# A change to a kernel

A Trainium2 kernel in raw Bass. Each change is traced through the code before it is run; then its result is given, and at the end why.

## The inputs

From the reference program:

~~~python
kernel_name = 'mk_gps_d2_gnn_r32_3c14df'
~~~

The reference program's inputs, by name, type and shape:

~~~text
x: float32 [3125, 256]
src: int32 [50000]
dst: int32 [50000]
L0_gnn_W: float32 [256, 256]
L0_gnn_att_src: float32 [256]
L0_gnn_att_dst: float32 [256]
L0_gnn_bias: float32 [256]
L0_gnn_W_ih: float32 [1024, 256]
L0_gnn_W_hh: float32 [1024, 256]
L0_mix_w_qkv: float32 [256, 768]
L0_mix_b_qkv: float32 [768]
L0_mix_kln_g: float32 [32]
L0_mix_kln_b: float32 [32]
L0_mix_vln_g: float32 [32]
L0_mix_vln_b: float32 [32]
L0_mix_w1: float32 [256, 256]
L0_mix_b1: float32 [256]
L0_mix_w2: float32 [256, 256]
L0_mix_b2: float32 [256]
L0_ffn_gate_w: float32 [256, 8]
L0_ffn_gate_b: float32 [8]
L0_ffn_W1: float32 [8, 256, 512]
L0_ffn_b1: float32 [8, 512]
L0_ffn_W2: float32 [8, 512, 256]
L0_ffn_b2: float32 [8, 256]
L1_gnn_W: float32 [256, 256]
L1_gnn_attn_l: float32 [8, 32]
L1_gnn_attn_r: float32 [8, 32]
L1_mix_Wqkv: float32 [256, 768]
L1_mix_Wproj: float32 [256, 256]
L1_mix_bproj: float32 [256]
L1_mix_ln_g: float32 [256]
L1_mix_ln_b: float32 [256]
L1_mix_Wg1: float32 [256, 64]
L1_mix_bg1: float32 [64]
L1_mix_Wg2: float32 [64, 256]
L1_mix_bg2: float32 [256]
L1_ffn_Wg: float32 [256, 8]
L1_ffn_bg: float32 [8]
L1_ffn_W1: float32 [8, 256, 512]
L1_ffn_b1: float32 [8, 512]
L1_ffn_W2: float32 [8, 512, 256]
L1_ffn_b2: float32 [8, 256]
~~~

## The kernel

This version passes the check below. Parts that the changes do not touch are left out, as marked.

~~~python
from contextlib import ExitStack
import concourse.bass as bass
from concourse import mybir
F32 = mybir.dt.float32
BF16 = mybir.dt.bfloat16
I32 = mybir.dt.int32
I16 = mybir.dt.int16
ALU = mybir.AluOpType
ACT = mybir.ActivationFunctionType
AX = mybir.AxisListType
MAX = bass.bass_isa.ReduceOp.max
N, E = 3125, 50000
P, NT = 125, 25
D = 256
KD = D // 128
HEADS, HC = 8, 32
NE, HID = 8, 512
# ... lines 18 to 25 left out
BW = 4
# ... lines 27 to 31 left out
ROWS = 128
NB = (2 * N + NE * (ROWS - 1)) // ROWS
EC = E // P
class Chain:
    def __init__(self, eng, sem, per):
        self.eng, self.sem, self.per = eng, sem, per
        self.base, self.n = 0, 0
    def step(self, t):
        self.base, self.n = t * self.per, 0
    def link(self, ins):
        ins.then_inc(self.sem, 1)
        self.n += 1
        self.eng.wait_ge(self.sem, self.base + self.n)
    def close(self):
        assert self.n == self.per, self.n
class Stage(ExitStack):
    def __init__(self, nc):
        super().__init__()
        self.nc, self.sems = nc, []
    def sem(self, name):
        self.sems.append(self.nc.alloc_semaphore(name))
        return self.sems[-1]
    def __exit__(self, *error):
        super().__exit__(*error)
        if not error[0]:
            self.nc.clear_and_free_semaphores(self.sems)
            self.nc.all_engine_barrier()
class Memory:
    pass
def table_width(H):
    return D + 2 if H == 1 else D + H
def tile_cols(t):
    return bass.ds(t * P, P)
def valid(t):
    return not isinstance(t, int) or 0 <= t < NT
def pipelined(eng, body, lag, slots=2):
    first = 1 + (lag + 1) // 2 if slots == 2 else -(-(lag + 2) // slots)
    for t in range(slots * first):
        body(t, t % slots)
    with eng.Fori(first, NT // slots) as b:
        for u in range(slots):
            body(b * slots + u, u)
    for t in range(NT // slots * slots, NT + lag):
        body(t, t % slots)
def wait_count(eng, sem, value):
    if not isinstance(value, int) or value > 0:
        eng.wait_ge(sem, value)
def row_of(t3, t):
    return t3[:, bass.ds(t, 1), :].rearrange("p a d -> p (a d)")
def by_feature(bank):
    return bank[:, 0:KD * 128].rearrange("p (k n) -> p k n", k=KD)[:, :, 0:P]
# ... lines 83 to 89 left out
    c.link(pool.affine_select(out=m.before[:, :], in_=m.before[:, :], pattern=[[1, P]],
                              compare_op=ALU.is_ge, fill=0.0, base=-1, channel_multiplier=-1))
    c.link(pool.memset(m.headmask[:, :], 1.0))
    hm = m.headmask[:, :].rearrange("p (g c) -> p g c", c=HC)
    c.link(pool.affine_select(out=hm, in_=hm, pattern=[[-HC, 4], [0, HC]], compare_op=ALU.is_ge,
                              fill=0.0, base=0, channel_multiplier=1))
    c.link(pool.affine_select(out=hm, in_=hm, pattern=[[HC, 4], [0, HC]], compare_op=ALU.is_ge,
                              fill=0.0, base=HC - 1, channel_multiplier=-1))
# ... lines 98 to 103 left out
def edge_tables(nc, m, src, dst, x, w):
    C = 5
    SPLIT = 14
    with Stage(nc) as c:
        def sb(n, s, d=F32):
            return c.enter_context(nc.sbuf_tensor(n, s, d))
        def sem(n):
            return c.sem(n)
# ... lines 112 to 117 left out
        first = sb("edge_first", [128, NT + 1])
# ... lines 119 to 134 left out
        half = sb("edge_half", [P, NT])
        bits = sb("edge_bits", [P, NT], I32)
        other = sb("edge_other", [P, NT])
        shifted = sb("edge_shifted", [P, NT])
        loaded, chain, counted, summed = sem("edge_loaded"), sem("edge_chain"), sem("edge_counted"), sem("edge_summed")
        joined, stored, setup, tabled, turned = sem("edge_joined"), sem("edge_stored"), sem("edge_setup"), sem("edge_tabled"), sem("edge_turned")
        rows_set, last_set = sem("edge_rows_set"), sem("edge_last_set")
        node_in, flipped, node_kept, meaned, counts_out, const_set = [
            sem("edge_" + n) for n in ("node_in", "flipped", "node_kept", "meaned", "counts_out", "const_set")]
        ident_set, bias_set, ones_set, signed = [sem("edge_" + n) for n in ("ident_set", "bias_set", "ones_set", "signed")]
        x_in = [sem(f"edge_x_in{i}") for i in range(NT // C)]
        x_rows = x.rearrange("(t p) d -> p t d", p=P)
        with nc.Block() as block:
# ... lines 148 to 160 left out
            def _(sp):
# ... lines 162 to 170 left out
                sp.dma_start(m.edges[E:E + PAD, :].rearrange("(p c) x -> p c x", p=128), pad[:, :, :]).then_inc(stored, 16)
                sp.wait_ge(stored, 48)
            @block.gpsimd
            def _(pool):
                pool.memset(next_first[:, :], N).then_inc(last_set, 1)
# ... lines 176 to 185 left out
            def _(v):
# ... lines 187 to 198 left out
                v.memset(cnt[:, 0:1], 0.0).then_inc(counted, 1)
# ... lines 200 to 203 left out
                v.tensor_scalar(cnt[:, SPLIT:NT + 1], cnt[:, SPLIT:NT + 1], -0.5, 0.5 * EC, ALU.mult, ALU.add).then_inc(counted, 1)
                for b in range(KD):
                    v.wait_ge(flipped, b + 1)
                    v.tensor_copy(m.nodew[:, b, :], m.bank[2 + b][:, 0:D + 2]).then_inc(node_kept, 1)
                for i in range(NT // C):
                    v.wait_ge(x_in[i], 32)
                    for t in range(i * C, (i + 1) * C):
# ... lines 211 to 217 stand in the diff
                k.link(v.tensor_copy(unordered[:, :], m.bank[0][0:1, 64:66]))
                v.wait_ge(setup, 4)
                k.link(v.tensor_copy(start_i[:, :], first[:, 0:NT]))
                k.link(v.tensor_scalar(start_i[:, :], start_i[:, :], 9, None, ALU.arith_shift_right))
                k.link(v.tensor_copy(start[:, :], start_i[:, :]))
# ... lines 223 to 234 left out
                v.wait_ge(turned, 1)
                v.tensor_copy(m.steps[:, :, :].rearrange("o x g -> o (x g)"), m.bank[1][0:1, 0:512]).then_inc(rows_set, 1)
            @block.tensor
            def _(pe):
# ... lines 239 to 247 left out
                pe.wait_ge(ones_set, 1)
                pe.wait_ge(counted, 2)
# ... lines 250 to 254 left out
                ins.then_inc(turned, 1)
        order_edges(nc, m, c, unordered, pairs, dstf, first)
def order_edges(nc, m, c, unordered, pairs, dstf, first):
    def sb(n, s, d=F32):
        return c.enter_context(nc.sbuf_tensor("order_" + n, s, d))
# ... lines 260 to 267 left out
    low_set, chain, owned, ranked, placed, moved, gone, go = [
        c.sem("order_" + n) for n in ("low_set", "chain", "owned", "ranked", "placed", "moved", "gone", "go")]
    def flags(eng):
        _, r = nc.values_load_multi_w_load_instructions(unordered[0:1, 0:2], engines=[eng.engine], min_val=0, max_val=P)
        return r[0] + r[1]
    with nc.Block() as block:
# ... lines 274 to 287 left out
        def _(v):
            with v.If(flags(v) > 0):
                k = Chain(v, chain, 8)
                v.wait_ge(low_set, 1)
                v.tensor_copy(front[:, :], first[0:P, 0:NT]).then_inc(low_set, 1)
                v.wait_ge(low_set, 2)
                with v.Fori(0, EC) as i:
                    k.step(i)
                    k.link(v.tensor_scalar(reached[:, :], low[:, :], dstf[:, bass.ds(i, 1)], None, ALU.is_le))
# ... lines 297 to 305 left out
                    k.link(v.tensor_copy(pair[:, :], pairs[:, bass.ds(i, 1), :].rearrange("p a x -> p (a x)")))
                    v.sem_inc(placed, 1)
                    k.close()
        @block.tensor
        def _(pe):
            with pe.If(flags(pe) > 0):
                with pe.Fori(0, EC) as i:
# ... lines 313 to 320 stand in the diff
    k.link(v.tensor_scalar(half, half, 0.5, None, ALU.mult))
    k.link(v.tensor_tensor(half, half, half, ALU.mult))
    k.link(v.tensor_tensor(other, stats[:, :, 2], stats[:, :, 5], ALU.add))
    k.link(v.scalar_tensor_tensor(var, other, 1.0 / D, half, ALU.mult, ALU.add))
def normalise(nc, m, tag):
    with Stage(nc) as c:
        half, other, shifted = [c.enter_context(nc.sbuf_tensor(tag + n, [P, NT], F32)) for n in ("_half", "_other", "_shifted")]
        bits = c.enter_context(nc.sbuf_tensor(tag + "_bits", [P, NT], I32))
        meaned, rooted = c.sem(tag + "_meaned"), c.sem(tag + "_rooted")
# ... lines 330 to 336 stand in the diff
        return c.enter_context(nc.sbuf_tensor(n, s, F32))
    m.nodew = sb("w0_node", [128, KD, D + 2])
    m.gatew = sb("w0_gates", [128, KD, 3 * D])
    m.gbias = sb("w0_gbias", [P, D])
# ... lines 341 to 359 left out
    for x, n in enumerate(("g", "b")):
        for h in range(4):
            jobs.append((m.kgb[h * HC:(h + 1) * HC, x:x + 1], w["L0_mix_kln_" + n].rearrange("(c o) -> c o", o=1)))
        jobs.append((m.vgb[:, x, :].rearrange("p (h c) -> p h c", c=HC),
                     w["L0_mix_vln_" + n].rearrange("(o c) -> o c", o=1).to_broadcast([4, HC]).partition_broadcast(128)))
    return jobs + [(m.w1[:, :, :], w["L0_mix_w1"].rearrange("(k p) d -> p k d", p=128)),
                   (m.w2[:, :, :], w["L0_mix_w2"].rearrange("(k p) d -> p k d", p=128)),
                   (m.b1[:, :], w["L0_mix_b1"].rearrange("(k p) -> p k", p=128)),
                   (m.b2[:, :], w["L0_mix_b2"].partition_broadcast(P)),
                   (gn[:, 0:2, :], w["L0_gnn_W_ih"][0:D, :].rearrange("(k p) d -> p k d", p=128)),
# ... lines 370 to 502 stand in the diff
    LOAD = 8
    LATE = 4
    with Stage(nc) as c:
        def sb(n, s, d=F32):
            return c.enter_context(nc.sbuf_tensor(tag + n, s, d))
        def sem(n):
            return c.sem(tag + n)
        rows = sb("_rows", [128, R, BW, W])
# ... lines 511 to 515 left out
        if H == 1:
            wts = sb("_wts", [128, 2, BW, 1])
            won = sb("_won", [128, 2, BW, P])
            ident = sb("_ident", [128, 128], BF16)
# ... lines 520 to 527 left out
        landed, freed, split, split_chain, marked, turned, kept, scored, zchain, zed, exped, weighed, summed, added = [
            sem(n) for n in ("_landed", "_freed", "_split", "_split_chain", "_marked", "_turned", "_kept", "_scored", "_zchain", "_zed",
# ... lines 530 to 540 left out
        def valid(p):
            return 0 <= p < STEPS
        def column(eng, kind, top):
            held = {}
            def of(i):
                lo = i // LOAD * LOAD
# ... lines 547 to 554 left out
        with nc.Block() as block:
            @block.sync
            def _(sp):
                done = summed if H == 1 else weighed
                last_of = column(sp, DONE, STEPS)
                for q in range(NBLK):
                    last = last_of(q - LATE) if 0 <= q - LATE < NBLK - R else None
                    sp.wait_ge(gathered[q % R], (q // R + 1) * (16 * BW))
                    sp.sem_inc(landed, 1)
                    if last is not None:
                        sp.wait_ge(done, last)
                        sp.sem_inc(freed, 1)
            @block.gpsimd
            def _(pool):
                for q in range(NBLK):
                    if q == R:
                        bounds.gpsimd(pool)
                    if q >= R:
                        pool.wait_ge(freed, q - R + 1)
                    for w in range(BW):
                        at = (q * BW + w) * 2
                        pool.indirect_dma_start(rows[:, q % R, w, :], None, m.table[H],
                                                bass.IndirectOffsetOnAxis(ap=m.eall[:, at:at + 1], axis=0)).then_inc(gathered[q % R], 16)
# ... lines 578 to 676 left out
                def add(p):
                    v.wait_ge(summed, p + 1)
                    v.wait_ge(own_in, min(p + 1, NT))
                    if p > 0:
                        v.wait_ge(added, p)
                    acc = row_of(m.acc[:, :, 0:W], tile_of(p))
                    v.tensor_tensor(acc, acc, sum_banks[p % 2][0:P, 0:W], ALU.add).then_inc(added, 1)
# ... lines 684 to 729 left out
        def sb(n, s):
            return c.enter_context(nc.sbuf_tensor("cell_" + n, s, F32))
        def sem(n):
            return c.sem("cell_" + n)
# ... lines 734 to 740 left out
        inv, agged, tanhed, turned, kept, gated, acted = sem("inv"), sem("agged"), sem("tanhed"), sem("turned"), sem("kept"), sem("gated"), sem("acted")
# ... lines 742 to 807 left out
def experts(nc, m, tag, gw, gb, W1, b1, W2, b2, weighted, jobs, out):
    B, C = 5, 5
    NC = 2 * NT
    SX, SW, SY = 4, 4, 4
    normalise(nc, m, tag + "_ln")
    with Stage(nc) as c:
        def sb(n, s, d=F32):
            return c.enter_context(nc.sbuf_tensor(tag + n, s, d))
        def sem(n):
            return c.sem(tag + n)
        gws = sb("_gws", [128, KD, NE])
        gbs = sb("_gbs", [P, NE])
        shift = sb("_shift", [P, NT])
        xst = sb("_xst", [128, 2, KD, P])
# ... lines 822 to 836 left out
        part = sb("_part", [P, NT, NE])
# ... lines 838 to 841 left out
        first = sb("_first", [128, NE])
# ... lines 843 to 847 left out
        lo = sb("_lo", [P, NC])
        hi = sb("_hi", [P, NC])
# ... lines 850 to 873 left out
        def halves(u, x):
            at = (u % 2 * 2 + x) * C
            return w2_rows[0:P, at:at + C, :]
        loaded, w2_in, b2_in, b1_in, jobs_in, rows_stored, out_stored = [
            sem(n) for n in ("_loaded", "_w2_in", "_b2_in", "_b1_in", "_jobs_in", "_rows_stored", "_out_stored")]
        chain, numbered, normed, turned, staged, logged, kept = [
            sem(n) for n in ("_chain", "_numbered", "_normed", "_turned", "_staged", "_logged", "_kept")]
# ... lines 881 to 886 left out
        yy_in = [sem(f"_yy_in{s}") for s in range(2)]
        flipped, flat, hidden, bent, made, summed, halved, used = [
# ... lines 889 to 896 left out
        with nc.Block() as block:
            @block.sync
            def _(sp):
# ... lines 900 to 904 left out
                for i in range(0, NT, C):
                    sp.wait_ge(normed, i + C)
                    copy_rows(sp, m.xrows.rearrange("(t p) d -> p t d", p=P)[:, i:i + C, :], m.acc[:, i:i + C, 0:D], rows_stored)
# ... lines 908 to 910 left out
                for j in range(NB):
                    s = j % SW
                    if s == 0:
                        e = experts_of(sp, j, SW)
                    if j >= SW:
                        sp.wait_ge(bent, j - SW + 1)
                    sp.dma_start(w1[:, s, :, :], W1[bass.ds(e[s], 1), :, :].rearrange("a (k p) h -> p (a k) h", p=128)).then_inc(w_in[s], 16)
# ... lines 918 to 930 stand in the diff
                    sp.wait_ge(used, NT)
                    copy_rows(sp, out.rearrange("(t p) d -> p t d", p=P)[:, NT - C:NT, :], m.xs[:, NT - C:NT, :], out_stored)
                    sp.wait_ge(out_stored, 32 * (NT // C))
            @block.gpsimd
            def _(pool):
# ... lines 936 to 945 left out
                pool.iota(spare[:, :], pattern=[[ROWS, NB]], base=2 * N + 1, channel_multiplier=1,
                          allow_small_or_imprecise_dtypes=True).then_inc(numbered, 1)
                pool.memset(zero[:, :], 0.0).then_inc(numbered, 1)
                def gather(j):
                    if j >= SX:
                        pool.wait_ge(flipped, j - SX + 1)
                    pool.indirect_dma_start(xb[:, j % SX, :], None, m.xrows,
                                            bass.IndirectOffsetOnAxis(ap=src_i[:, j:j + 1], axis=0)).then_inc(x_in[j % SX], 16)
# ... lines 954 to 966 left out
            def _(pe):
                def turn(t):
                    pe.wait_ge(normed, t + 1)
                    if t >= 2:
                        pe.wait_ge(staged, t - 1)
                    for k in range(KD):
                        ins = pe.transpose(m.bank[t % 2][:, k * 128:k * 128 + P], m.acc[:, t, k * 128:(k + 1) * 128], m.ident[0:P, 0:P])
                    ins.then_inc(turned, 1)
# ... lines 975 to 982 left out
                def rank(i):
                    pe.wait_ge(masked, i + 1)
                    at = both[:, i * B:(i + 1) * B, :].rearrange("p t e -> p (t e)")
# ... lines 986 to 1065 left out
            def _(v):
# ... lines 1067 to 1069 left out
                def norm(t):
                    v.tensor_scalar(m.acc[:, t, 0:D], row_of(m.xs, t), m.rstd[:, t:t + 1], shift[:, t:t + 1],
                                    ALU.mult, ALU.add).then_inc(normed, 1)
# ... lines 1073 to 1140 left out
                for g in range(NC // C):
                    s = g % 2
                    at = slice(g * C, (g + 1) * C)
# ... lines 1144 to 1149 left out
                    v.tensor_tensor(hot_lo[:, s, :, :], lane[:, :].unsqueeze(1).to_broadcast([P, C, 128]),
                                    lo[:, at].unsqueeze(2).to_broadcast([P, C, 128]), ALU.is_equal).then_inc(hot, 1)
# ... lines 1152 to 1172 left out
                def finish(j, e):
                    v.wait_ge(made, j + 1)
                    if j >= SY:
                        v.wait_ge(y_out[j % SY], 16 * (j // SY))
                    v.tensor_tensor(y[:, j % SY, :], out_banks[j % 2][:, 0:D], b2s[:, bass.ds(e, 1), :].rearrange("p a d -> p (a d)"),
                                    ALU.add).then_inc(summed, 1)
                v.wait_ge(b2_in, 16)
                for j in range(NB + 2):
                    if j < NB:
                        lay(j)
                    if j >= 2:
# ... lines 1184 to 1214 stand in the diff
    m.lngT = sb("w1_lng", [128, KD])
    m.lnbT = sb("w1_lnb", [128, KD])
    al = m.al = sb("w1_attn", [128, 2, D])
    jobs = [(m.nodew[:, :, 0:D], w["L1_gnn_W"].rearrange("(k p) d -> p k d", p=128)),
            (al[:, 0, :], w["L1_gnn_attn_l"].rearrange("h c -> (h c)").partition_broadcast(128)),
            (al[:, 1, :], w["L1_gnn_attn_r"].rearrange("h c -> (h c)").partition_broadcast(128)),
# ... lines 1221 to 1247 stand in the diff
    W = D + 2
    C = 5
    with Stage(nc) as c:
        def sb(n, s):
            return c.enter_context(nc.sbuf_tensor("nt0_" + n, s, F32))
        def sem(n):
            return c.sem("nt0_" + n)
        shift = sb("shift", [P, NT])
        xn = sb("xn", [P, 4, D])
        chain, normed, added, turned, staged, rowed, row_kept, moved, ones_set, stored, edges_in = [
            sem(n) for n in ("chain", "normed", "added", "turned", "staged", "rowed", "row_kept", "moved", "ones_set", "stored", "edges_in")]
        table = m.table[1].rearrange("(t p) w -> p t w", p=P)
        with nc.Block() as block:
            @block.vector
            def _(v):
                v.scalar_tensor_tensor(shift[:, :], m.mean[:, :], -1.0, m.rstd[:, :], ALU.mult, ALU.mult).then_inc(chain, 1)
                v.wait_ge(chain, 1)
                def give(i):
                    v.wait_ge(row_kept, (i + 1) * C)
                    v.tensor_copy(m.adm[:, i * C:(i + 1) * C, 0:1], m.acc[:, i * C:(i + 1) * C, D + 1:D + 2]).then_inc(moved, 1)
                    v.wait_ge(moved, i + 1)
                    v.memset(m.acc[:, i * C:(i + 1) * C, D + 1:D + 2], 1.0).then_inc(ones_set, 1)
                for t in range(NT):
                    if t >= 4:
                        v.wait_ge(turned, t - 3)
                        v.wait_ge(added, t - 3)
                    v.tensor_scalar(xn[:, t % 4, :], m.xs[:, t, :], m.rstd[:, t:t + 1], shift[:, t:t + 1],
                                    ALU.mult, ALU.add).then_inc(normed, 1)
                    if t >= C and t % C == 4:
                        give(t // C - 1)
                    if t >= 1:
                        v.wait_ge(normed, t)
                        v.tensor_tensor(m.xs[:, t - 1, :], m.xs[:, t - 1, :], xn[:, (t - 1) % 4, :], ALU.add).then_inc(added, 1)
                v.wait_ge(normed, NT)
                v.tensor_tensor(m.xs[:, NT - 1, :], m.xs[:, NT - 1, :], xn[:, (NT - 1) % 4, :], ALU.add).then_inc(added, 1)
# ... lines 1283 to 1286 left out
            def _(a):
                for t in range(NT + 2):
                    if t < NT:
                        a.wait_ge(turned, t + 1)
                        a.activation(m.xT[:, :, tile_cols(t)], by_feature(m.bank[t % 2]), ACT.Copy).then_inc(staged, 1)
                    if t >= 2:
                        a.wait_ge(rowed, t - 1)
                        a.activation(m.acc[:, t - 2, 0:W], m.bank[2 + t % 2][0:P, 0:W], ACT.Copy).then_inc(row_kept, 1)
# ... lines 1295 to 1313 left out
            def _(sp):
                sp.dma_start(m.eall[:, :].rearrange("p (q x) -> p q x", x=2 * BW),
                             m.edges[0:NBLK * BLOCK, :].rearrange("(q p w) x -> p q (w x)", p=128, w=BW)).then_inc(edges_in, 16)
                for to, of in jobs:
                    sp.dma_start(to, of).then_inc(jobs_in, 16)
                for i in range(NT // C):
                    sp.wait_ge(ones_set, i + 1)
                    copy_rows(sp, table[:, i * C:(i + 1) * C, :], m.acc[:, i * C:(i + 1) * C, 0:table_width(1)], stored)
                sp.wait_ge(stored, 32 * (NT // C))
class Mix0:
    G = 2 * HEADS
    NUM, DEN = 9, 5
    B = 5
    KV = 8
    W = 129
    KEYS = 4
# ... lines 1330 to 1333 left out
    def __init__(self, nc, m, c, weights_in, loads):
        def sb(n, s, d=F32):
            return c.enter_context(nc.sbuf_tensor("mix0_" + n, s, d))
# ... lines 1337 to 1339 left out
        self.var = sb("var", [P, 2, self.B, self.G])
        self.rs = sb("rs", [P, 2, self.B, self.G])
        self.bits = sb("bits", [P, self.B, self.G], I32)
        self.part = sb("part", [P, self.B, self.G])
# ... lines 1344 to 1362 left out
        first = self.KEYS + (self.B - 1) * self.NUM // self.DEN + 5
# ... lines 1364 to 1369 left out
        m, kv, W = self.m, self.kv, self.W
# ... lines 1371 to 1469 left out
        for late, lo, hi in ((22, 0, self.BENT), (34, self.BENT, NT)):
# ... lines 1471 to 1547 left out
        var, rs, part = self.var[:, b % 2, :, :], self.rs[:, b % 2, :, :], self.part[:, :, :]
# ... lines 1549 to 1563 left out
        gain, shift = [m.vgb[:, x, :].unsqueeze(1).to_broadcast([128, KD, 128]) for x in range(2)]
# ... lines 1565 to 1576 left out
class Mix1:
    KEYS = 2
# ... lines 1579 to 1582 left out
    B = 5
    def __init__(self, nc, m, c):
        def sb(n, s, d=F32):
            return c.enter_context(nc.sbuf_tensor("mix1_" + n, s, d))
# ... lines 1587 to 1592 left out
        self.part = sb("part", [128, KD, NT])
        self.den = sb("den", [128, KD])
        self.zeros = sb("zeros", [P, 128])
        self.bias = sb("bias", [128, KD])
# ... lines 1597 to 1735 left out
        def sb(n, s):
            return c.enter_context(nc.sbuf_tensor("fin1_" + n, s, F32))
        def sem(n):
            return c.sem("fin1_" + n)
        rden = sb("rden", [P, NT, HEADS])
        e = sb("e", [P, 4, D])
        chain, inverted, scaled, lowered, exped, lifted, added = [
            sem(n) for n in ("chain", "inverted", "scaled", "lowered", "exped", "lifted", "added")]
        with nc.Block() as block:
            @block.gpsimd
            def _(pool):
                pool.wait_ge(inverted, 1)
                for t in range(NT):
                    o = m.acc[:, t, 0:D].rearrange("p (h c) -> p h c", c=HC)
                    pool.tensor_tensor(o, o, rden[:, t, :].unsqueeze(2).to_broadcast([P, HEADS, HC]), ALU.mult).then_inc(scaled, 1)
            @block.scalar
            def _(a):
                for t in range(NT + 1):
                    if t < NT:
                        a.wait_ge(scaled, t + 1)
                        if t >= 4:
                            a.wait_ge(lifted, t - 3)
                        a.activation(e[:, t % 4, :], m.acc[:, t, 0:D], ACT.Relu, scale=-1.0).then_inc(lowered, 1)
                    if t >= 1:
                        a.wait_ge(lowered, t)
                        a.activation(e[:, (t - 1) % 4, :], e[:, (t - 1) % 4, :], ACT.Exp, scale=-1.0).then_inc(exped, 1)
# ... lines 1762 to 1776 left out
def copy_rows(eng, to, of, sem):
    eng.dma_start(to[0:112], of[0:112]).then_inc(sem, 16)
    eng.dma_start(to[112:P], of[112:P]).then_inc(sem, 16)
def root_of(v, k, root, shifted, var, bits, part):
    k.link(v.tensor_scalar(shifted, var, EPS, None, ALU.add))
    k.link(v.tensor_scalar(bits, shifted.bitcast(I32), 1, None, ALU.arith_shift_right))
    k.link(v.tensor_scalar(root.bitcast(I32), bits, -1.0, float(0x5F3759DF), ALU.mult, ALU.add))
    for _ in range(3):
        k.link(v.scalar_tensor_tensor(part, shifted, -0.5, root, ALU.mult, ALU.mult))
        k.link(v.tensor_tensor(part, part, root, ALU.mult))
        k.link(v.scalar_tensor_tensor(root, part, 1.5, root, ALU.add, ALU.mult))
class Bounds:
    def __init__(self, nc, m, c, tag, H, rooms):
        def sb(n, s, d=F32):
            return c.enter_context(nc.sbuf_tensor(tag + "_b" + n, s, d))
        def sem(n):
            return c.sem(tag + "_b" + n)
# ... lines 1794 to 1799 left out
        W = table_width(H)
        self.nc, self.m, self.H = nc, m, H
# ... lines 1802 to 1819 left out
            sem(n) for n in ("_chain", "_ended", "_crossed", "_toped", "_spreaded", "_far_set", "_link_up", "_hot", "_turned", "_fetched",
                             "_widened", "_spread", "_bound", "_go")]
    def flag(self, eng):
        _, r = self.nc.values_load_multi_w_load_instructions(self.far[0:1, 0:1], engines=[eng.engine], min_val=0, max_val=1)
# ... lines 1824 to 1835 left out
        m, H, one, wide = self.m, self.H, self.one, self.wide
# ... lines 1837 to 1853 left out
        nc, m, H = self.nc, self.m, self.H
# ... lines 1855 to 1876 left out
        nc, m, H = self.nc, self.m, self.H
# ... lines 1878 to 1915 left out
def program(nc, w, out):
    m = Memory()
    m.edges = nc.dram_tensor("edge_list", [E + PAD, 2], I32).ap()
    m.table = {H: nc.dram_tensor(f"table{H}", [N, table_width(H)], F32).ap() for H in (1, HEADS)}
    m.xrows = nc.dram_tensor("xrows", [N, D], F32).ap()
    m.yrows = nc.dram_tensor("yrows", [2 * N + NB * ROWS, D], F32).ap()
    with ExitStack() as c:
        c.enter_context(nc.allow_non_contiguous_dma(reason="biases of a few hundred elements, one per partition"))
        def sb(n, s, d=F32):
            return c.enter_context(nc.sbuf_tensor(n, s, d))
        m.bank = [c.enter_context(nc.psum_tensor(f"bank{i}", [128, 512], F32)) for i in range(8)]
        m.ident = sb("ident", [128, 128])
        m.ones = sb("ones", [128, 128])
        m.before = sb("before", [P, P])
# ... lines 1930 to 1932 left out
        m.xs = sb("xs", [P, NT, D])
        m.xT = sb("xT", [128, KD, N])
        m.acc = sb("acc", [P, NT, D + HEADS])
        m.adm = sb("adm", [P, NT, 2 * HEADS])
        m.mean = sb("mean", [P, NT])
        m.rstd = sb("rstd", [P, NT])
        m.var = sb("var", [P, NT])
        m.stats = sb("stats", [P, NT, 6])
        m.steps = sb("steps", [1, 4, 128], I32)
        m.kv = sb("kv", [128, KD, 128])
        m.cw = sb("cw", [P, 2, NT])
        m.btab = sb("btab", [1, NB], I32)
        m.eall = sb("eall", [128, NBLK * BW * 2], I32)
        with ExitStack() as layer:
            jobs = weights0(nc, m, layer, w)
            weights_in = nc.alloc_semaphore("weights0_in")
            edge_tables(nc, m, w["src"], w["dst"], w["x"], w)
            node_tables0(nc, m, jobs, weights_in)
            edge_sums(nc, m, "es0", 1, lambda c: Mix0(nc, m, c, weights_in, 16 * len(jobs)))
            graph_attention0(nc, m)
        with ExitStack() as layer:
# ... lines 1954 to 1965 stand in the diff
                w["L1_ffn_W2"], w["L1_ffn_b2"], False, [], out)
_INS = ["x", "src", "dst", "L0_gnn_W", "L0_gnn_att_src", "L0_gnn_att_dst", "L0_gnn_bias", "L0_gnn_W_ih",
        "L0_mix_w_qkv", "L0_mix_b_qkv", "L0_mix_kln_g", "L0_mix_kln_b", "L0_mix_vln_g", "L0_mix_vln_b",
        "L0_mix_w1", "L0_mix_b1", "L0_mix_w2", "L0_mix_b2", "L0_ffn_gate_w", "L0_ffn_gate_b", "L0_ffn_W1",
        "L0_ffn_b1", "L0_ffn_W2", "L0_ffn_b2", "L1_gnn_W", "L1_gnn_attn_l", "L1_gnn_attn_r", "L1_mix_Wqkv",
        "L1_mix_Wproj", "L1_mix_bproj", "L1_mix_ln_g", "L1_mix_ln_b", "L1_mix_Wg1", "L1_mix_bg1",
# ... lines 1972 to 1986 left out
~~~

## The check

Each version is built for the chip and then run in the instruction-level simulator with its race detector on. The run must end, and the outputs must be finite and agree with the reference within bounds. A version can fail by a data race, a semaphore race, a deadlock, NaN or inf, wrong values, a read of memory that it has not written, or a refusal by the build. The simulator fills memory that was never written with NaN and refuses most reads of bytes that still belong to an earlier tile.

## Change 1, to the kernel above

~~~diff
--- before.py
+++ after.py
@@ -211,7 +211,7 @@
                         ins = v.bn_stats(m.stats[:, t, :], m.xs[:, t, :])
                 ins.then_inc(counts_out, 1)
                 v.wait_ge(counts_out, 1)
-                moments(v, meaned, m.stats, m.mean[:, :], m.var[:, :], half[:, :], other[:, :])
+                moments(v, Chain(v, meaned, 0), m.stats, m.mean[:, :], m.var[:, :], half[:, :], other[:, :])
                 root_of(v, k, m.rstd[:, :], shifted[:, :], m.var[:, :], bits[:, :], half[:, :])
                 v.wait_ge(summed, 1)
                 k.link(v.tensor_copy(first[:, :], m.bank[0][:, 0:NT + 1]))
@@ -313,8 +313,7 @@
                     pe.wait_ge(owned, i + 1)
                     pe.matmul(m.bank[2][0:P, 0:NT], m.before[:, :], own[:, :], start=True, stop=True)
                     pe.matmul(m.bank[2][:, 64:64 + NT], m.ones[0:P, :], own[:, :], start=True, stop=True).then_inc(ranked, 1)
-def moments(v, chained, stats, mean, var, half, other):
-    k = Chain(v, chained, 0)
+def moments(v, k, stats, mean, var, half, other):
     k.link(v.tensor_tensor(mean, stats[:, :, 1], stats[:, :, 4], ALU.add))
     k.link(v.tensor_tensor(half, stats[:, :, 1], stats[:, :, 4], ALU.subtract))
     k.link(v.tensor_scalar(mean, mean, 0.5, None, ALU.mult))
@@ -330,7 +329,7 @@
         with nc.Block() as block:
             @block.vector
             def _(v):
-                moments(v, meaned, m.stats, m.mean[:, :], m.var[:, :], half[:, :], other[:, :])
+                moments(v, Chain(v, meaned, 0), m.stats, m.mean[:, :], m.var[:, :], half[:, :], other[:, :])
                 root_of(v, Chain(v, rooted, 0), m.rstd[:, :], shifted[:, :], m.var[:, :], bits[:, :], half[:, :])
 def weights0(nc, m, c, w):
     def sb(n, s):
@@ -370,133 +369,6 @@
                    (gn[:, 2:4, :], w["L0_gnn_W_ih"][3 * D:4 * D, :].rearrange("(k p) d -> p k d", p=128)),
                    (gn[:, 4:6, :], w["L0_gnn_W_ih"][2 * D:3 * D, :].rearrange("(k p) d -> p k d", p=128)),
                    (m.gbias[:, :], w["L0_gnn_bias"].partition_broadcast(P))]
-class GateHidden:
-    def __init__(self, nc, m, c):
-        def sb(n, s):
-            return c.enter_context(nc.sbuf_tensor("gate_" + n, s, F32))
-        self.m = m
-        self.rstd2, self.scale3, self.shift3, self.part = [sb(n, [P, NT]) for n in ("rstd2", "scale3", "shift3", "part")]
-        self.bits = c.enter_context(nc.sbuf_tensor("gate_bits", [P, NT], I32))
-        self.x3 = sb("x3", [P, 2, D])
-        self.x3T = sb("x3T", [128, 2, KD, P])
-        (self.chain, self.rows3, self.turned, self.scaled, self.made, self.bent) = [
-            c.sem("gate_" + n) for n in ("chain", "rows3", "turned", "scaled", "made", "bent")]
-    def vector_start(self, v):
-        m, rstd2 = self.m, self.rstd2
-        k = Chain(v, self.chain, 0)
-        k.link(v.tensor_tensor(rstd2[:, :], m.rstd[:, :], m.rstd[:, :], ALU.mult))
-        k.link(v.tensor_tensor(rstd2[:, :], rstd2[:, :], m.var[:, :], ALU.mult))
-        root_of(v, k, self.scale3[:, :], self.shift3[:, :], rstd2[:, :], self.bits[:, :], self.part[:, :])
-        k.link(v.tensor_tensor(self.scale3[:, :], m.rstd[:, :], self.scale3[:, :], ALU.mult))
-        k.link(v.scalar_tensor_tensor(self.shift3[:, :], m.mean[:, :], -1.0, self.scale3[:, :], ALU.mult, ALU.mult))
-    def vector(self, v, t, s):
-        m = self.m
-        if valid(t):
-            wait_count(v, self.turned, t - 1)
-            v.tensor_scalar(self.x3[:, s, :], row_of(m.xs, t), self.scale3[:, bass.ds(t, 1)], self.shift3[:, bass.ds(t, 1)],
-                            ALU.mult, ALU.add).then_inc(self.rows3, 1)
-        if valid(t - 1):
-            v.wait_ge(self.turned, t)
-            wait_count(v, self.made, t - 2)
-            for b in range(KD):
-                ins = v.tensor_scalar(self.x3T[:, 1 - s, b, :], m.bank[5 - s][:, b * 128:b * 128 + P], m.lngT[:, b:b + 1],
-                                      m.lnbT[:, b:b + 1], ALU.mult, ALU.add)
-            ins.then_inc(self.scaled, 1)
-    def tensor(self, pe, t, s):
-        m = self.m
-        if valid(t):
-            pe.wait_ge(self.rows3, t + 1)
-            wait_count(pe, self.scaled, t - 1)
-            for b in range(KD):
-                ins = pe.transpose(m.bank[4 + s][:, b * 128:b * 128 + P], self.x3[:, s, b * 128:(b + 1) * 128], m.ident[0:P, 0:P])
-            ins.then_inc(self.turned, 1)
-        if valid(t - 2):
-            pe.wait_ge(self.scaled, t - 1)
-            wait_count(pe, self.bent, t - 3)
-            for b in range(KD):
-                ins = pe.matmul(m.bank[6 + s][0:D // 4, 0:P], m.wg1[:, b, :], self.x3T[:, s, b, :], start=(b == 0), stop=(b == KD - 1))
-            ins.then_inc(self.made, 1)
-    def scalar(self, a, t, s):
-        m = self.m
-        if valid(t - 3):
-            a.wait_ge(self.made, t - 2)
-            a.activation(m.hgT[:, tile_cols(t - 3)], m.bank[7 - s][0:D // 4, 0:P], ACT.Gelu, bias=m.bg1[:, 0:1]).then_inc(self.bent, 1)
-def node_tables(nc, m, tag, H, with_gate=False):
-    W = D + 2 * H
-    C = 5
-    with Stage(nc) as c:
-        def sb(n, s):
-            return c.enter_context(nc.sbuf_tensor(tag + n, s, F32))
-        def sem(n):
-            return c.sem(tag + n)
-        shift = sb("_shift", [P, NT])
-        xn = sb("_xn", [P, 2, D])
-        xst = sb("_xst", [128, 2, KD, P])
-        chain, normed, added, turned, staged, rowed, row_kept, ones_set, stored = [
-            sem(n) for n in ("_chain", "_normed", "_added", "_turned", "_staged", "_rowed", "_row_kept", "_ones_set", "_stored")]
-        gate = GateHidden(nc, m, c) if with_gate else None
-        with nc.Block() as block:
-            @block.vector
-            def _(v):
-                if with_gate:
-                    gate.vector_start(v)
-                v.scalar_tensor_tensor(shift[:, :], m.mean[:, :], -1.0, m.rstd[:, :], ALU.mult, ALU.mult).then_inc(chain, 1)
-                v.wait_ge(chain, 1)
-                if H == 1:
-                    v.memset(m.acc[:, :, D + 1:D + 2], 1.0).then_inc(ones_set, 1)
-                def body(t, s):
-                    if valid(t):
-                        wait_count(v, turned, t - 1)
-                        v.tensor_scalar(xn[:, s, :], row_of(m.xs, t), m.rstd[:, bass.ds(t, 1)], shift[:, bass.ds(t, 1)],
-                                        ALU.mult, ALU.add).then_inc(normed, 1)
-                    if valid(t - 3):
-                        v.wait_ge(rowed, t - 2)
-                        v.tensor_copy(row_of(m.adm[:, :, 0:H], t - 3), m.bank[3 - s][0:P, D + H:W])
-                        v.tensor_copy(row_of(m.acc[:, :, 0:D + H], t - 3), m.bank[3 - s][0:P, 0:D + H]).then_inc(row_kept, 1)
-                    if valid(t) and not with_gate:
-                        v.wait_ge(normed, t + 1)
-                        x_t = row_of(m.xs, t)
-                        v.tensor_tensor(x_t, x_t, xn[:, s, :], ALU.add).then_inc(added, 1)
-                    if with_gate:
-                        gate.vector(v, t, s)
-                pipelined(v, body, 3)
-            @block.scalar
-            def _(a):
-                def body(t, s):
-                    if valid(t):
-                        a.wait_ge(turned, t + 1)
-                        wait_count(a, rowed, t - 1)
-                        a.activation(xst[:, s, :, :], by_feature(m.bank[s]), ACT.Copy)
-                        a.activation(m.xT[:, :, tile_cols(t)], by_feature(m.bank[s]), ACT.Copy).then_inc(staged, 1)
-                    if with_gate:
-                        gate.scalar(a, t, s)
-                pipelined(a, body, 3 if with_gate else 0)
-            @block.tensor
-            def _(pe):
-                def body(t, s):
-                    if valid(t):
-                        pe.wait_ge(normed, t + 1)
-                        wait_count(pe, staged, t - 1)
-                        for k in range(KD):
-                            ins = pe.transpose(m.bank[s][:, k * 128:k * 128 + P], xn[:, s, k * 128:(k + 1) * 128], m.ident[0:P, 0:P])
-                        ins.then_inc(turned, 1)
-                    if valid(t - 2):
-                        pe.wait_ge(staged, t - 1)
-                        wait_count(pe, row_kept, t - 3)
-                        for k in range(KD):
-                            ins = pe.matmul(m.bank[2 + s][0:P, 0:W], xst[:, s, k, :], m.nodew[:, k, 0:W], start=(k == 0), stop=(k == KD - 1))
-                        ins.then_inc(rowed, 1)
-                    if with_gate:
-                        gate.tensor(pe, t, s)
-                pipelined(pe, body, 2)
-            @block.sync
-            def _(sp):
-                if H == 1:
-                    sp.wait_ge(ones_set, 1)
-                for i in range(0, NT, C):
-                    sp.wait_ge(row_kept, i + C)
-                    copy_rows(sp, m.table[H].rearrange("(t p) w -> p t w", p=P)[:, i:i + C, :], m.acc[:, i:i + C, 0:table_width(H)], stored)
-                sp.wait_ge(stored, 32 * (NT // C))
 def edge_sums(nc, m, tag, H, side_of=None):
     R, O = 8, 4
     W = table_width(H)
@@ -918,13 +790,13 @@
                     sp.dma_start(b1s[:, s, :], b1t[:, bass.ds(e[s], 1), :].rearrange("p a k -> p (a k)")).then_inc(w_in[s], 16)
                 for s in range(SY):
                     sp.wait_ge(y_out[s], 16 * (NB // SY))
-                for i in range(0, NT, C):
+                for i in range(0, NT if out is not None else 0, C):
                     u = i // C
                     if u >= 2:
                         sp.wait_ge(used, i - C)
                     for x in range(2):
                         copy_rows(sp, halves(u, x), m.yrows[x * N:(x + 1) * N, :].rearrange("(t p) d -> p t d", p=P)[:, i:i + C, :], yy_in[u % 2])
-                    if out is not None and u >= 1:
+                    if u >= 1:
                         sp.wait_ge(used, i)
                         copy_rows(sp, out.rearrange("(t p) d -> p t d", p=P)[:, i - C:i, :], m.xs[:, i - C:i, :], out_stored)
                 if out is not None:
@@ -1184,31 +1056,23 @@
                         if (j - 2) % SW == 0:
                             e = experts_of(v, j - 2, SW)
                         finish(j - 2, e[(j - 2) % SW])
-                for i in range(0, NT, C):
+                for i in range(0, NT if out is not None else 0, C):
                     u = i // C
                     v.wait_ge(yy_in[u % 2], 64 * (u // 2 + 1))
                     for t in range(i, i + C):
                         x = row_of(m.xs, t)
                         for h, done in ((0, halved), (1, used)):
-                            part_of = halves(u, h)[:, t - i, :]
-                            if weighted:
-                                v.scalar_tensor_tensor(x, part_of, m.cw[:, h, t:t + 1], x, ALU.mult, ALU.add).then_inc(done, 1)
-                            else:
-                                v.tensor_tensor(x, x, part_of, ALU.add).then_inc(done, 1)
+                            v.tensor_tensor(x, x, halves(u, h)[:, t - i, :], ALU.add).then_inc(done, 1)
                             if h == 0:
                                 v.wait_ge(halved, t + 1)
-                        if out is None:
-                            v.wait_ge(used, t + 1)
-                            v.bn_stats(row_of(m.stats, t), x)
 def weights1(nc, m, c, w):
     def sb(n, s):
         return c.enter_context(nc.sbuf_tensor(n, s, F32))
     GH = D // 4
-    m.nodew = sb("w1_node", [128, KD, D + 2 * HEADS])
+    m.nodew = sb("w1_node", [128, KD, D + 2 * HEADS + GH])
     m.wqkv = sb("w1_qkv", [128, KD, 3 * D])
     m.wproj = sb("w1_proj", [128, KD, D])
     m.bproj = sb("w1_bproj", [P, D])
-    m.wg1 = sb("w1_g1", [128, KD, GH])
     m.wg2 = sb("w1_g2", [GH, D])
     m.bg1 = sb("w1_bg1", [GH, 1])
     m.bg2 = sb("w1_bg2", [128, KD])
@@ -1221,27 +1085,171 @@
             (m.wqkv[:, :, :], w["L1_mix_Wqkv"].rearrange("(k p) d -> p k d", p=128)),
             (m.wproj[:, :, :], w["L1_mix_Wproj"].rearrange("(k p) d -> p k d", p=128)),
             (m.bproj[:, :], w["L1_mix_bproj"].partition_broadcast(P)),
-            (m.wg1[:, :, :], w["L1_mix_Wg1"].rearrange("(k p) d -> p k d", p=128)),
+            (m.nodew[:, :, D + 2 * HEADS:], w["L1_mix_Wg1"].rearrange("(k p) d -> p k d", p=128)),
             (m.wg2[:, :], w["L1_mix_Wg2"]),
             (m.bg1[:, :], w["L1_mix_bg1"].rearrange("(p o) -> p o", o=1)),
             (m.bg2[:, :], w["L1_mix_bg2"].rearrange("(k p) -> p k", p=128)),
             (m.lngT[:, :], w["L1_mix_ln_g"].rearrange("(k p) -> p k", p=128)),
             (m.lnbT[:, :], w["L1_mix_ln_b"].rearrange("(k p) -> p k", p=128))]
     return jobs
-def score_columns1(nc, m):
-    al = m.al
-    with Stage(nc) as c2:
-        pr = c2.enter_context(nc.sbuf_tensor("w1_prod", [128, KD, 2, D], F32))
-        chain = c2.sem("w1_chain")
+def combine_tables1(nc, m):
+    GH = D // 4
+    W = D + 2 * HEADS + GH
+    C = 5
+    ENDS = (10, 18, NT)
+    GROUP = 4
+    groups = [range(i, min(i + GROUP, NT)) for i in range(0, NT, GROUP)]
+    with Stage(nc) as c:
+        def sb(n, s, d=F32):
+            return c.enter_context(nc.sbuf_tensor("ct1_" + n, s, d))
+        def sem(n):
+            return c.sem("ct1_" + n)
+        yy = sb("yy", [P, 2, 2, C, D])
+        pr = sb("pr", [128, KD, 2, D])
+        half, other, shifted, shift, rho = [sb(n, [P, NT]) for n in ("half", "other", "shifted", "shift", "rho")]
+        bits = sb("bits", [P, NT], I32)
+        bias = sb("bias", [GH, 1])
+        xn = sb("xn", [P, 4, D])
+        tail = sb("tail", [P, NT, HEADS + GH])
+        yy_in = [sem(f"yy_in{i}") for i in range(2)]
+        (first, weighed, used, counted, chain, normed, turned, staged, rowed, row_kept, stored, biased, scaled, gated, zturned, bent) = [
+            sem(n) for n in ("first", "weighed", "used", "counted", "chain", "normed", "turned", "staged", "rowed", "row_kept", "stored",
+                             "biased", "scaled", "gated", "zturned", "bent")]
+        table = m.table[HEADS].rearrange("(t p) w -> p t w", p=P)
         with nc.Block() as block:
+            @block.sync
+            def _(sp):
+                def load(u):
+                    for x in range(2):
+                        copy_rows(sp, yy[:, u % 2, x, :, :], m.yrows[x * N:(x + 1) * N, :].rearrange("(t p) d -> p t d", p=P)[:, u * C:(u + 1) * C, :],
+                                  yy_in[u % 2])
+                def store(u):
+                    sp.wait_ge(row_kept, (u + 1) * C)
+                    copy_rows(sp, table[:, u * C:(u + 1) * C, :], m.acc[:, u * C:(u + 1) * C, 0:table_width(HEADS)], stored)
+                load(0)
+                load(1)
+                for u in range(NT // C):
+                    if u + 2 < NT // C:
+                        sp.wait_ge(used, (u + 1) * C)
+                        load(u + 2)
+                    if u >= 2:
+                        store(u - 2)
+                for u in range(NT // C - 2, NT // C):
+                    store(u)
+                sp.wait_ge(stored, 32 * (NT // C))
+            @block.gpsimd
+            def _(pool):
+                for t in range(NT + 1):
+                    if t < NT:
+                        u, y = t // C, yy[:, t // C % 2, 0, t % C, :]
+                        if t % C == 0:
+                            pool.wait_ge(yy_in[u % 2], 64 * (u // 2 + 1))
+                        pool.tensor_tensor(y, y, m.cw[:, 0, t:t + 1].to_broadcast([P, D]), ALU.mult).then_inc(weighed, 1)
+                    if t >= 1:
+                        pool.wait_ge(weighed, t)
+                        pool.tensor_tensor(m.xs[:, t - 1, :], m.xs[:, t - 1, :], yy[:, (t - 1) // C % 2, 0, (t - 1) % C, :], ALU.add).then_inc(first, 1)
             @block.vector
             def _(v):
                 k = Chain(v, chain, 0)
                 for b in range(KD):
                     for x in range(2):
-                        k.link(v.tensor_tensor(pr[:, b, x, :], m.nodew[:, b, 0:D], al[:, x, :], ALU.mult))
+                        k.link(v.tensor_tensor(pr[:, b, x, :], m.nodew[:, b, 0:D], m.al[:, x, :], ALU.mult))
                         at = D + x * HEADS
                         k.link(v.tensor_reduce(m.nodew[:, b, at:at + HEADS], pr[:, b, x, :].rearrange("p (h c) -> p h c", c=HC), AX.X, ALU.add))
+                v.wait_ge(biased, 1)
+                k.link(v.tensor_tensor(bias[:, :], m.bg1[:, :], m.bank[6][0:GH, 0:1], ALU.add))
+                for b in range(KD):
+                    gate = m.nodew[:, b, D + 2 * HEADS:W]
+                    ins = v.tensor_scalar(gate, gate, m.lngT[:, b:b + 1], None, ALU.mult)
+                ins.then_inc(scaled, 1)
+                def add(t):
+                    u = t // C
+                    if t % C == 0:
+                        v.wait_ge(yy_in[u % 2], 64 * (u // 2 + 1))
+                    v.wait_ge(first, t + 1)
+                    v.scalar_tensor_tensor(m.xs[:, t, :], yy[:, u % 2, 1, t % C, :], m.cw[:, 1, t:t + 1], m.xs[:, t, :],
+                                           ALU.mult, ALU.add).then_inc(used, 1)
+                def stats(t):
+                    v.wait_ge(used, t + 1)
+                    v.bn_stats(m.stats[:, t, :], m.xs[:, t, :]).then_inc(counted, 1)
+                def norms(lo, hi):
+                    at = slice(lo, hi)
+                    v.wait_ge(counted, hi)
+                    moments(v, k, m.stats[:, at, :], m.mean[:, at], m.var[:, at], half[:, at], other[:, at])
+                    root_of(v, k, m.rstd[:, at], shifted[:, at], m.var[:, at], bits[:, at], half[:, at])
+                    k.link(v.scalar_tensor_tensor(shift[:, at], m.mean[:, at], -1.0, m.rstd[:, at], ALU.mult, ALU.mult))
+                def norm(t):
+                    if t >= 4:
+                        v.wait_ge(turned, t - 3)
+                    v.tensor_scalar(xn[:, t % 4, :], m.xs[:, t, :], m.rstd[:, t:t + 1], shift[:, t:t + 1], ALU.mult, ALU.add).then_inc(normed, 1)
+                done, ready = 0, 0
+                for t in range(NT):
+                    add(t)
+                    if t >= 1 and t not in ENDS:
+                        stats(t - 1)
+                    if done < ready:
+                        norm(done)
+                        done += 1
+                    if t + 1 in ENDS:
+                        stats(t)
+                        norms(ready, t + 1)
+                        ready = t + 1
+                while done < NT:
+                    norm(done)
+                    done += 1
+                k.link(v.tensor_tensor(rho[:, :], m.rstd[:, :], m.rstd[:, :], ALU.mult))
+                k.link(v.tensor_tensor(other[:, :], rho[:, :], m.var[:, :], ALU.mult))
+                root_of(v, k, rho[:, :], shifted[:, :], other[:, :], bits[:, :], half[:, :])
+                v.wait_ge(row_kept, NT)
+                v.tensor_copy(m.adm[:, :, 0:HEADS], tail[:, :, 0:HEADS])
+                gates = tail[:, :, HEADS:]
+                v.tensor_tensor(gates, gates, rho[:, :].unsqueeze(2).to_broadcast([P, NT, GH]), ALU.mult).then_inc(gated, 1)
+            @block.scalar
+            def _(a):
+                for t in range(NT + 2):
+                    if t < NT:
+                        a.wait_ge(turned, t + 1)
+                        a.activation(m.xT[:, :, tile_cols(t)], by_feature(m.bank[t % 2]), ACT.Copy).then_inc(staged, 1)
+                    if t >= 2:
+                        row = m.bank[2 + t % 2]
+                        a.wait_ge(rowed, t - 1)
+                        a.activation(m.acc[:, t - 2, 0:D + HEADS], row[0:P, 0:D + HEADS], ACT.Copy)
+                        a.activation(tail[:, t - 2, :], row[0:P, D + HEADS:W], ACT.Copy).then_inc(row_kept, 1)
+                for g, tiles in enumerate(groups):
+                    n = len(tiles) * P
+                    a.wait_ge(zturned, g + 1)
+                    a.activation(m.hgT[:, tiles[0] * P:tiles[0] * P + n], m.bank[4 + g % 2][0:GH, 0:n], ACT.Gelu, bias=bias[:, 0:1]).then_inc(bent, 1)
+            @block.tensor
+            def _(pe):
+                for b in range(KD):
+                    ins = pe.matmul(m.bank[6][0:GH, 0:1], m.nodew[:, b, D + 2 * HEADS:W], m.lnbT[:, b:b + 1], start=(b == 0), stop=(b == KD - 1))
+                ins.then_inc(biased, 1)
+                for t in range(NT + 1):
+                    if t < NT:
+                        pe.wait_ge(normed, t + 1)
+                        if t >= 2:
+                            pe.wait_ge(staged, t - 1)
+                        for b in range(KD):
+                            ins = pe.transpose(m.bank[t % 2][:, b * 128:b * 128 + P], xn[:, t % 4, b * 128:(b + 1) * 128], m.ident[0:P, 0:P])
+                        ins.then_inc(turned, 1)
+                    if t == 1:
+                        pe.wait_ge(scaled, 1)
+                    if t >= 1:
+                        u = t - 1
+                        pe.wait_ge(staged, u + 1)
+                        if u >= 2:
+                            pe.wait_ge(row_kept, u - 1)
+                        for b in range(KD):
+                            ins = pe.matmul(m.bank[2 + u % 2][0:P, 0:W], m.xT[:, b, tile_cols(u)], m.nodew[:, b, 0:W], start=(b == 0), stop=(b == KD - 1))
+                        ins.then_inc(rowed, 1)
+                pe.wait_ge(gated, 1)
+                for g, tiles in enumerate(groups):
+                    if g >= 2:
+                        pe.wait_ge(bent, g - 1)
+                    for t in tiles:
+                        at = (t - tiles[0]) * P
+                        ins = pe.transpose(m.bank[4 + g % 2][0:GH, at:at + P], tail[:, t, HEADS:], m.ident[0:P, 0:P])
+                    ins.then_inc(zturned, 1)
 def due(i, first, num, den, count=NT):
     return [t for t in range(count) if first + t * num // den == i]
 def node_tables0(nc, m, jobs, jobs_in):
@@ -1954,12 +1962,10 @@
             jobs = weights1(nc, m, layer, w)
             experts(nc, m, "ffn0", w["L0_ffn_gate_w"], w["L0_ffn_gate_b"], w["L0_ffn_W1"], w["L0_ffn_b1"],
                     w["L0_ffn_W2"], w["L0_ffn_b2"], True, jobs, None)
-            score_columns1(nc, m)
             m.kT = layer.enter_context(nc.sbuf_tensor("kT", [128, KD, N], F32))
             m.hgT = layer.enter_context(nc.sbuf_tensor("hgT", [D // 4, N], F32))
             m.nmax = layer.enter_context(nc.sbuf_tensor("nmax", [128, KD], F32))
-            normalise(nc, m, "ln1")
-            node_tables(nc, m, "nt1", HEADS, True)
+            combine_tables1(nc, m)
             edge_sums(nc, m, "es1", HEADS, lambda c: Mix1(nc, m, c))
             finish1(nc, m)
         experts(nc, m, "ffn1", w["L1_ffn_Wg"], w["L1_ffn_bg"], w["L1_ffn_W1"], w["L1_ffn_b1"],
~~~

### Trace

1. The hunks in order.
   - `moments` now takes a Chain instead of a semaphore. Its two old callers pass `Chain(v, meaned, 0)`.
   - `GateHidden` and `node_tables` go, with banks 0-7, `xst`, `x3` and `x3T`.
   - In `experts`, the final combine loops on sync and vector become empty when `out is None`. The weighted branch and the `bn_stats` there go.
   - `weights1` widens `m.nodew` to D+16+64 = 336 columns. `m.wg1` goes and its job lands in columns 272:336.
   - `score_columns1` is replaced by `combine_tables1`: `yy`, `pr`, `xn`, `tail`, `rho`, `bias`, 18 semaphores and banks 0-6.
   - `program` drops three calls and adds one.

2. `moments` callers. The chain was built inside with `per` 0 and is now built outside with the same values, so the waits are 1, 2, ... as before. The new caller passes the AP `m.stats[:, at, :]`, then indexed `[:, :, 1]`. Indexing an AP again already occurs in `halves(u, x)[:, t - i, :]`. All operands have hi-lo columns: 10, 8 and 7.

3. Experts with `out` None. Do waits remain on `used`, `halved` or `yy_in` with no increment? In the printed lines, those on sync sit inside the empty loop or under `if out is not None:`, and those on vector sit in the empty loop. Lines 986 to 1065 are left out. Are the rows in `m.yrows` complete before the next stage reads them? `sp.wait_ge(y_out[s], 16 * (NB // SY))` stays: NB = 7266//128 = 56, so 224 per slot, 14 stores each. `Stage.__exit__` adds a barrier.

4. Names. `m.wg1` was read only by `GateHidden` in the printed text. `m.al`, `m.lngT`, `m.lnbT` and `m.bg1` are filled by the jobs, whose count is unchanged. The wait for `jobs_in` is in left-out lines that the diff does not alter. The semaphore tuple has 16 names on each side, and `ct1_` names do not repeat.

5. Loads of `yy`. `load(u)` makes four DMAs, hence 64 on `yy_in[u % 2]`. Pool and vector wait `64 * (u // 2 + 1)`: 64 for u=0 and 1, 128 for 2 and 3, 192 for 4. Can load(2) overwrite slot 0 while pool reads it, or satisfy an old wait? It is issued after `used` ≥ 5, and each `used` follows `v.wait_ge(first, t + 1)`, where `first` follows pool's read of `yy`. Both waits for u=0 have therefore passed. Load(3) needs `used` 10 and load(4) needs 15. Each group has its full count before the next on that semaphore starts, which meets the DMA page's warning about two DMAs in flight sharing one semaphore. Within one load, the exact full total of 64 is awaited.

6. Pool loop. t=0 multiplies `yy[..0..]`. t=1 multiplies tile 1, waits `weighed` 1, then adds tile 0 into `xs`. t=25 waits 25 and adds tile 24. At t=10 pool enters slot 0 after `yy_in[0]` ≥ 128. The Trainium skill, GPSIMD page, warns that Pool instructions are not a barrier between cores, but the dependent add waits on `weighed`. Operands are SBUF only, so Pool may touch them.

7. Vector `add` and `stats`. At t=9: add(9), stats(8), then `t + 1 in ENDS` gives stats(9), with `counted` 10 and norms(0,10). At t=10 `t not in ENDS` fails, so stats(9) is not repeated, and norm(0) runs. At t=17: stats(16), norm(7), stats(17), norms(10,18), `counted` 18. At t=18 stats is skipped and norm(8) runs. At t=24: stats(23), norm(14), stats(24), norms(18,25), `counted` 25. The tail issues norm(15) to norm(24). Each `bn_stats` waits `used` t+1, so the same-engine read-after-write is covered. `rstd` and `shift` are linked before any norm.

8. Does the pipeline lock? norm(t) waits `turned` t-3, so it needs only the transpose of tile t-4, whose `normed` is earlier on vector. PE at t=0 transposes; at t=1 it transposes, waits `scaled` 1, waits `staged` 1, and does row 0. Scalar at t=1 waits `turned` 2, and at t=2 waits `turned` 3, then `rowed` 1. PE at t=3 handles u=2 and waits `row_kept` 1, which scalar gives in its trip 2 once row 0 exists. At t=12, u=11 needs `row_kept` 10, given in scalar trip 11. At t=25, u=24 needs 23, given in scalar trip 24 after `rowed` 23. Scalar trips 25 and 26 need 24 and 25. No cycle appears; sync's stores are waited on by nobody else.

9. Start-up order. PE forms lnb times the unscaled gate columns into bank 6, then raises `biased`. Vector writes nodew 256:272 meanwhile, disjoint from 272:336. It scales the gate in place only after `v.wait_ge(biased, 1)`, on the second matmul; the TensorE page says matmuls complete in program order. Could `scaled` cover only b=1? Vector is strict FIFO, so the increment on the last also follows b=0 and the score columns.

10. Banks. Transposes of t use bank t%2 after `staged` ≥ t-1, so tile t-2 has been read. Rows use bank 2+u%2 after `row_kept` ≥ u-1. Scalar's t-2 has t's parity, the same bank. 336 fp32 fit in 512. The bias uses bank 6 alone. Final groups use banks 4 and 5 with four tiles, 500 columns, and the seventh holds tile 24; `bent` ≥ g-1 frees the bank. Each transpose clears only bits, not data, per the PSUM page, and nothing accumulates there.

11. `tail` and `acc`. Scalar writes `acc` 0:264 and then `tail` 72 = 336-264 columns, incrementing on the second; the FIFO covers the first. Stores wait `row_kept` 5, 10, ..., 25 and end at `stored` 160. Vector waits `row_kept` 25, copies 0:8 to `adm` and scales 8:72 in place, then `gated` releases PE. Does scalar see `bias` written? Its wait on `zturned` follows `gated`, which follows that link.

12. Values. The old gate input was (x-mean)·rstd·s, with s the inverse root of rstd²·var+EPS, then ·lng+lnb. The new row is xn @ (lng·Wg1), times `rho`, plus bg1 + lnb@Wg1: identical algebra. `root_of` writes `rho` while its var is `other`, so nothing is overwritten early. The columns of l and r stay at D and D+8. `xs` gets both weighted halves from the same base.

13. Space. New in the stage: yy 20480, pr 4096, xn 4096, tail 7200 and small ones about 600, near 36.5 KB. Printed persistent buffers come to about 88 KB, layer weights about 15 KB, `kT` and `hgT` 37.5 KB, near 177 KB against about 208 KiB. Several left-out tensors are small by neighbouring shapes, though not confirmed.

14. Forecast. No fault followed from the printed lines. The riskiest new access is the reuse of `yy` slots across sync, pool and vector, closed by `sp.wait_ge(used, (u + 1) * C)` together with `v.wait_ge(first, t + 1)`. The in-place gate scaling is next, closed by `biased` and `scaled`. What remains open is hidden lines only, so a pass is expected.

Verdict before the run: it passes the check (chance of passing: 90 in 100).

### Result

The version passed the check.

## Why change 1 passed

A near version failed with a data race:

~~~text
RaceCondition: Single-core race (core 0)
READ(stats) without proper synchronization with prior op WRITE(stats) which is DVE instruction #1897, but this READ is only synchronized with DVE instructions through #1895.
Prior Instruction I-27879 : DVE BNStats wait:S[ct1_used]>=18 out=[dt.float32@stats_set+102:[[150, 125], [1, 6]]] in=[dt.float32@xs_set+4352:[[6400, 125], [1, 256]]]  update:S[ct1_counted]++1
Current Instruction I-27881 : DVE TensorTensor wait:S[ct1_counted]>=18 out=[dt.float32@mean_set+10:[[25, 125], [1, 8]]] in=[dt.float32@stats_set+61:[[150, 125], [6, 8]], dt.float32@stats_set+64:[[150, 125], [6, 8]]] op=AluOpType.add  update:S[ct1_chain]++1
~~~

From that version to this one:

~~~diff
--- before.py
+++ after.py
@@ -1186,5 +1186,5 @@
                 for t in range(NT):
                     add(t)
-                    if t >= 1:
+                    if t >= 1 and t not in ENDS:
                         stats(t - 1)
                     if done < ready:
~~~

The easiest place to break is the count on `counted`. `norms` relies on `v.wait_ge(counted, hi)` meaning that exactly tiles 0 to hi-1 have their statistics. At an end tile, `stats(t)` runs early, so `if t >= 1 and t not in ENDS:` must stop the next trip from repeating it. With the guard, `counted` reaches 10, 18 and 25 on `stats(9)`, `stats(17)` and `stats(24)`, the last ones each batch needs.

The near version lacks `and t not in ENDS`. At t=10 it runs `stats(9)` again, so `counted` is 11. Tiles 10 to 16 bring it to 18, and the wait for 18 passes while `stats(17)` may still be writing. The message shows this: the writer I-27879 writes `stats_set+102`, which is 17·6, hence tile 17, after `ct1_used` ≥ 18. The reader I-27881 reads eight tiles from `stats_set+61`, tiles 10 to 17, under `ct1_counted` ≥ 18. It is the first tensor operation of `moments`.

The deciding rule comes from the message: program order on the vector engine does not synchronise this read; in this kernel an exact count on `counted` does. The Trainium skill's VectorE page agrees that its drain does not make a same-engine read-after-write safe. By count (not run), the third batch would slip by two: 25 would be reached at `stats(22)`.

On a chip. No chip run of this version is shown, and a pass in the simulator leaves that open.

The trace in hindsight. Step 7 decided it: it walked t=9, 10, 17, 18 and 24, saw that `stats(9)` is not repeated, and recorded `counted` 10, 18 and 25. It did not spell out that a repeat would satisfy the next wait too early, and step 14 ranked the `yy` slots and gate scaling as riskier. Step 13 rested partly on left-out tensors; the pass settles that the space suffices. Steps 3 and 4 left unseen lines open, and the pass settles those for this check.

To carry over. When a batched loop runs a counted operation early at batch ends, check that the next trip does not repeat it, and recount the semaphore at each batch wait, since one extra increment lets a later wait pass before its last producer, even on the same vector engine.
